# A change to a kernel

A Trainium2 kernel in raw Bass for eight cores. Each change is traced through the code before it is run; then its result is given, and at the end why.

## The inputs

From the reference program:

~~~python
kernel_name = 'mk_seq_postln_d1_jaxref_1024_0dbc5d'
def setup_inputs(seed: int = 0):
    np.random.seed(seed)
    _w = jnp.asarray
    def _L0_attn_setup():
        import jax, jax.numpy as jnp
        import numpy as np
        B, L, D, H = (4, 4096, 1024, 16)
        HD = D // H
        SCALE = 1.0 / np.sqrt(HD)
        key = jax.random.key(seed)
        ks = jax.random.split(key, 6)
        x = jax.random.normal(ks[0], (B, L, D), dtype=jnp.float32)
        Wqkv_w = jax.random.normal(ks[1], (3 * D, D), dtype=jnp.float32) * (1.0 / np.sqrt(D))
        Wqkv_b = jax.random.normal(ks[2], (3 * D,), dtype=jnp.float32) * 0.02
        out_w = jax.random.normal(ks[3], (D, D), dtype=jnp.float32) * (1.0 / np.sqrt(D))
        out_b = jax.random.normal(ks[4], (D,), dtype=jnp.float32) * 0.02
        gamma_raw = jax.random.uniform(ks[5], (H,), dtype=jnp.float32, minval=0.0, maxval=2.0)
        return {'x': x, 'Wqkv_w': Wqkv_w, 'Wqkv_b': Wqkv_b, 'out_w': out_w, 'out_b': out_b, 'gamma_raw': gamma_raw}
    _L0_attn_in = _L0_attn_setup()
    def _L0_ffn_setup():
        import jax, jax.numpy as jnp
        import numpy as np
        D_IN, D_HID = (1024, 4096)
        def _ternary(key, shape):
            return jax.random.randint(key, shape, -1, 2).astype(jnp.float32)
        def _tlin(x, w, s):
            return jnp.einsum('bsi,oi->bso', x, w) * s
        key = jax.random.key(seed)
        ks = jax.random.split(key, 12)
        inv = lambda fan: 1.0 / np.sqrt(fan).astype(np.float32)
        return {'x': jax.random.normal(ks[0], (4, 2048, D_IN), dtype=jnp.float32), 'w1_w': _ternary(ks[1], (D_HID, D_IN)), 'w1_s': jax.random.uniform(ks[2], (D_HID,), dtype=jnp.float32) * inv(D_IN), 'w2_w': _ternary(ks[3], (D_HID, D_IN)), 'w2_s': jax.random.uniform(ks[4], (D_HID,), dtype=jnp.float32) * inv(D_IN), 'h1_w': _ternary(ks[5], (D_HID, D_HID)), 'h1_s': jax.random.uniform(ks[6], (D_HID,), dtype=jnp.float32) * inv(D_HID), 'h2_w': _ternary(ks[7], (D_HID, D_HID)), 'h2_s': jax.random.uniform(ks[8], (D_HID,), dtype=jnp.float32) * inv(D_HID), 'w3_w': _ternary(ks[9], (D_IN, D_HID)), 'w3_s': jax.random.uniform(ks[10], (D_IN,), dtype=jnp.float32) * inv(D_HID)}
    _L0_ffn_in = _L0_ffn_setup()
    _d = {
        "L0_attn_x": _L0_attn_in["x"],
        "L0_attn_Wqkv_w": _L0_attn_in["Wqkv_w"],
        "L0_attn_Wqkv_b": _L0_attn_in["Wqkv_b"],
        "L0_attn_out_w": _L0_attn_in["out_w"],
        "L0_attn_out_b": _L0_attn_in["out_b"],
        "L0_attn_gamma_raw": _L0_attn_in["gamma_raw"],
        "L0_ffn_w1_w": _L0_ffn_in["w1_w"],
        "L0_ffn_w1_s": _L0_ffn_in["w1_s"],
        "L0_ffn_w2_w": _L0_ffn_in["w2_w"],
        "L0_ffn_w2_s": _L0_ffn_in["w2_s"],
        "L0_ffn_h1_w": _L0_ffn_in["h1_w"],
        "L0_ffn_h1_s": _L0_ffn_in["h1_s"],
        "L0_ffn_h2_w": _L0_ffn_in["h2_w"],
        "L0_ffn_h2_s": _L0_ffn_in["h2_s"],
        "L0_ffn_w3_w": _L0_ffn_in["w3_w"],
        "L0_ffn_w3_s": _L0_ffn_in["w3_s"],
    }
    _x0 = _d["L0_attn_x"]
    _d["L0_attn_x"] = jax.random.normal(jax.random.fold_in(jax.random.key(seed), 1), (8, 2048, 1024), dtype=_x0.dtype)
    del _x0
    return _d
~~~

## The kernel

This version passes the check below. Parts that the changes do not touch are left out, as marked.

~~~python
import numpy as np
from contextlib import ExitStack
import concourse.bass as bass
import concourse.mybir as mybir
from concourse.bass_utils import run_bass_kernel_spmd
F32 = mybir.dt.float32
BF16 = mybir.dt.bfloat16
AF = mybir.ActivationFunctionType
ALU = mybir.AluOpType
D = 1024
T = 2048
H = 16
TW = 512
NW = T // TW
NCORE = 8
NCH = T // 128
CF = {}
_o = 0
for _n, _w in (("qkb", 16), ("outb", 8), ("s1", 32), ("s2", 32), ("s1h", 32), ("s2h", 32), ("s3", 8),
               ("gam", 16), ("l0125", 1), ("eps", 1), ("emat", 128), ("tri", 128), ("t1m", 128), ("cvr", 64)):
    CF[_n] = (_o, _w)
    _o += _w
NCF = _o
LEAD = (0, 1, 1, 0)
FILLS = [[(2, 1, 2, 1)] * 4,
# ... lines 26 to 28 left out
PRE = 24
PRE_BANK = (3, 4, 7, 0, 1, 2, 5, 6)
def q_tiles(w):
    return [("qk", w, ot) for ot in range(8)]
def k_tiles(w):
    return [("qk", w, ot) for ot in range(8, 16)]
def v_tiles(w):
    return [("v", w, i) for i in range(8)]
def u_tiles(tb):
    return [("u", tb, ot, th, wi) for i in range(16) for ot in (i, i + 16) for th in range(2) for wi in range(2)]
B22, B11, T1, T4, T3, T7, T6 = range(7)
GROUPS = [("h1", m) for m in range(16)] + [("h2", m) for m in range(16)] + [("w3", m) for m in range(4)]
NG = len(GROUPS)
PLACE = {("h1", 0): (0, 1, 2, 3, 4, 5, 6), ("h2", 0): (7, 8, 2, 3, 4, 0, 1), ("w3", 0): (5, 6, 2, 3, 4, 7, 8),
         ("h1", 1): (2, 3, 4, 5, 6, 7, 8), ("h2", 1): (0, 1, 4, 5, 6, 2, 3), ("w3", 1): (7, 8, 4, 5, 6, 0, 1)}
ROWS_AT = {0: 0, 1: 2}
PLAIN = (16, 32)
NEXT = {"h1": "h2", "h2": "w3"}
def prod(tb, g, k=0):
    return tb * (NG * 7 + 2) + g * 7 + sum(x < g for x in PLAIN) + k
def seven(tb, g):
    return tb * (NG - 2) + g - sum(x < g for x in PLAIN)
PAIR_A = {0: ((2, 7), (3, 8), (1, 9)), 1: ((8, 7), (9, 2), (1, 3))}
ROUND = (0, 4, 5, 6)
def unit_of(tb, g, role):
    if role in ("A11", "A12", "A21"):
        if g == 0 and role == "A21":
            return 10
        return PAIR_A[tb][("A11", "A12", "A21").index(role)][g % 2]
    if g == 0 and role == "A22":
        return 11
    return ROUND[(g + ("A22", "S5", "S2", "S1").index(role)) % 4]
# ... lines 61 to 75 left out
    after = len(tiles)
# ... lines 77 to 84 left out
def panel_of(tile):
    tb, ot = tile[1:3]
    return tb * 32 + 2 * (ot % 16) + ot // 16
def build():
    nc = bass.Bass("TRN2", target_bir_lowering=False)
    def din(name, shape, dtype=F32):
        return nc.dram_tensor(name, list(shape), dtype, kind="ExternalInput").ap()
# ... lines 92 to 101 left out
    yT = nc.dram_tensor("yT", [D, T], F32, kind="ExternalOutput").ap()
    x1d = nc.dram_tensor("x1d", [128, 16384], BF16, kind="Internal").ap()
    spd = nc.dram_tensor("spd", [4, 128, 15, 1024], BF16, kind="Internal").ap()
    TILES, STEP0, AFTER, ENDS = tile_order()
    NT = len(TILES)
    AT = {t: d for d, t in enumerate(TILES)}
    RING = (6, 7, 0, 1, 2, 3, 4, 5)
    def bank_of(d):
        if d < PRE:
            return PRE_BANK[d % 8]
        if d < AFTER:
            return d % 3
        if d < ENDS[0]:
            return RING[(d - ENDS[0]) % 8]
        if d < ENDS[1]:
            return RING[(d - ENDS[0]) % 8]
        return RING[d - ENDS[1]]
    BANK = [bank_of(d) for d in range(NT)]
    USE = []
    seen = [0] * 8
    UEND = []
# ... lines 123 to 127 left out
    PFIRST, PLAST = {}, {}
# ... lines 129 to 132 left out
    PAIRS = [d for d in range(NT) if TILES[d][0] == "u" and TILES[d][4] == 1]
    PAIRNO = {d: j for j, d in enumerate(PAIRS)}
    with ExitStack() as ctx:
        e = ctx.enter_context
        R = e(nc.sbuf_tensor("R", [128, 65536], BF16))
        X1T = e(nc.sbuf_tensor("X1T", [128, 16384], BF16))
        PB = e(nc.sbuf_tensor("PB", [128, 16384], BF16))
        MB = e(nc.sbuf_tensor("MB", [128, 512], F32))
        VR = e(nc.sbuf_tensor("VR", [128, 512], F32))
        RS = e(nc.sbuf_tensor("RS", [128, 512], F32))
        TP = e(nc.sbuf_tensor("TP", [128, 1024], BF16))
        TMPA = e(nc.sbuf_tensor("TMPA", [128, 1024], F32))
        CFS = e(nc.sbuf_tensor("CFS", [128, NCF], F32))
        CBS = e(nc.sbuf_tensor("CBS", [128, 256], BF16))
        GROW = e(nc.sbuf_tensor("GROW", [128, 16], F32))
        LOGG = e(nc.sbuf_tensor("LOGG", [128, 16], F32))
        GCC = e(nc.sbuf_tensor("GCC", [128, 16], F32))
        PS = [e(nc.psum_tensor(f"PS{i}", [128, 512], F32)) for i in range(8)]
        def sem(name):
            return e(nc.semaphore(name))
# ... lines 153 to 164 left out
        p_pr = sem("p_pr")
        v_s, v_c, v_tu, v_t, v_r, v_ac, v_q = (
            sem("v_s"), sem("v_c"), sem("v_tu"), sem("v_t"), sem("v_r"), sem("v_ac"), sem("v_q"))
        s_c, s_g, s_q = sem("s_c"), sem("s_g"), sem("s_q")
        p_dn, p_sc, p_tr, p_y, p_kv = sem("p_dn"), sem("p_sc"), sem("p_tr"), sem("p_y"), sem("p_kv")
        ev = [sem(f"ev{i}") for i in range(8)]
        v_tab, v_qt, v_m, v_kw, v_sg, v_st = (
            sem("v_tab"), sem("v_qt"), sem("v_m"), sem("v_kw"), sem("v_sg"), sem("v_st"))
        v_sq, v_mrs, v_ap, v_nrm = sem("v_sq"), sem("v_mrs"), sem("v_ap"), sem("v_nrm")
        s_gate, s_tab, s_y, s_sb, s_rb, s_ln, s_rs = (
            sem("s_gate"), sem("s_tab"), sem("s_y"), sem("s_sb"), sem("s_rb"), sem("s_ln"), sem("s_rs"))
        def cf(name, i=0, n=None):
            o, w = CF[name]
            return CFS[:, o + i: o + i + (w if n is None else n)]
        IDENT = CBS[:, 0:128]
        ONESM = CBS[:, 128:256]
# ... lines 181 to 183 left out
        KT = PS[7][:].bitcast(BF16)
        SC = (PS[3], PS[4])
        YB, KVB = PS[5], PS[6]
        def qw(w, c, t0=0, n=512):
            o = (w % 2) * 12288 + c * 512 + t0
            return R0a[:, o:o + n]
        def kw(w, c, t0=0, n=512):
            o = (w % 2) * 12288 + 4096 + c * 512 + t0
            return R0a[:, o:o + n]
        def vw(w, tt, i0, n):
            o = (w % 2) * 12288 + 8192 + tt * 1024 + i0
            return R0a[:, o:o + n]
        def qtil(c, i0=0, n=1024):
            o = 24576 + (c % 2) * 1024 + i0
            return R0a[:, o:o + n]
        KTW = R0a[:, 26624:27648]
        def amat(g, i0=0, n=1024):
            o = 27648 + g * 1024 + i0
            return R0a[:, o:o + n]
        def sbt(c):
            o = 29696 + (c % 2) * 512
            return R0a[:, o:o + 512]
        SF = R0f[:, 15360:15872]
        GC = R0f[:, 15872:16384]
        def yw(w, c=0, n=512):
            o = (w % 2) * 4096 + c * 512
            return R1a[:, o:o + n]
        def r1(oc, n=512):
            return R1f[:, 4096 + oc * 512: 4096 + oc * 512 + n]
        def w2(c, o, n):
            return R1a[:, 16384 + c * 1024 + o: 16384 + c * 1024 + o + n]
        def qkwt(ot, c):
            o = (ot // 8) * 8192 + c * 1024 + (ot % 8) * 128
            return PB[:, o:o + 128]
        MSK = R1f[:, 12288:14336]
        DQ = R1f[:, 14336:15360]
        WUP = R1f[:, 15360:16384]
        def xs(slot, c, n=512):
            o = slot * 4096 + c * 512
            return X1T[:, o:o + n]
        Rf = Ra.bitcast(F32)
        ONESF = CFS[:, CF["tri"][0]:CF["tri"][0] + 128]
        def place(p, i0, n):
            if p < 7:
                return Ra[:, 0:57344].rearrange("p (i q) -> p i q", q=3584)[:, i0:i0 + n, p * 512:p * 512 + 512]
            return X1T[:, (p - 7) * 8192:(p - 6) * 8192].rearrange("p (i q) -> p i q", q=512)[:, i0:i0 + n, :]
        def opnd(kind, tb, o, i):
            p = PLACE[kind, tb][o]
            a = i * 3584 + p * 512
            return Ra[:, a:a + 512] if p < 7 else X1T[:, (p - 7) * 8192 + i * 512:(p - 7) * 8192 + i * 512 + 512]
        def unit(u, o=0, n=2048):
            if u < 8:
                return PB[:, u * 2048 + o:u * 2048 + o + n]
            return Ra[:, 57344 + (u - 8) * 2048 + o:57344 + (u - 8) * 2048 + o + n]
        def unit_f(u, j):
            a = 28672 + (u - 8) * 1024 + j * 512
            return Rf[:, a:a + 512]
        XU = (2, 3, 1, 0)
        def x1(tb, th, c):
            if tb == 0:
                return xs(th, c)
            q = th * 8 + c
            return unit(XU[q // 4], (q % 4) * 512, 512)
        def r2(n, oc):
            a = ((n % 2) * 8 + oc) * 1792 + ROWS_AT[(n - 4) // 2] * 256
            return Rf[:, a:a + 512]
        def ln_row(n, oc, m=512):
            return r1(oc, m) if n < 4 else r2(n, oc)
        def ln_b(n, oc, m=512):
            return xs(n, oc, m)
        def ln_q(n, oc, m=512):
            return yw(n, oc, m)
        def mean_of(n):
            return MB[:] if n < 4 else (unit_f(8, 0), unit_f(9, 1))[n % 2]
        def var_of(n):
            return VR[:] if n < 4 else (unit_f(8, 1), unit_f(10, 0))[n % 2]
        def rstd_of(n):
            return RS[:] if n < 4 else (unit_f(9, 0), unit_f(10, 1))[n % 2]
        ACC = (VR[:], RS[:])
        ACCQ = (unit_f(11, 0), unit_f(11, 1))
        SQ = TP[:].bitcast(F32)
        TB12, TB21 = TP[:, 0:512], TP[:, 512:1024]
        EB, CB, MC = TMPA[:, 0:512], TMPA[:, 512:1024], MB[:]
        def staged(g):
            return TP[:] if g == 0 else unit(10 + g % 2, 0, 1024)
        def banks(G):
            return [PS[3 * (G % 2) + i][:] for i in range(3)]
        def gh(tb, g):
            return tb * 32 + g
        def ln_src(n, oc):
            return AT[("op", n, oc)]
        def tmpa(j):
            return TMPA[:, (j % 2) * 512:(j % 2) * 512 + 512]
        def evac(d):
            return ev[BANK[d]], USE[d] + 1
# ... lines 279 to 283 left out
        block = e(nc.Block())
        @block.sync
        def _(q):
            q.dma_start(out=CFS[:], in_=cfp).then_inc(d_cf, 16)
            q.dma_start(out=CBS[:], in_=cbp).then_inc(d_cb, 16)
            q.wait_ge(d_xv[3], 32)
            q.dma_start(out=TMPA[:], in_=vb).then_inc(d_vb, 16)
            q.wait_ge(p_dn, PRE)
            for w in range(NW):
                for oc in range(8):
                    if w > 0:
                        q.wait_ge(v_nrm, 8 * (w - 1) + oc + 1)
                    q.dma_start(out=r1(oc), in_=xTr[:, oc, w * TW:(w + 1) * TW]).then_inc(d_xr, 16)
            for w in range(NW):
                q.wait_ge(v_nrm, 8 * (w + 1))
                q.dma_start(out=x1d[:, w * 4096:(w + 1) * 4096], in_=X1T[:, w * 4096:(w + 1) * 4096]).then_inc(d_xs, 16)
            def store_rows(n):
                for oc in range(8):
                    q.wait_ge(v_nrm, 8 * n + oc + 1)
                    q.dma_start(out=yTr[:, oc, (n - 4) * TW:(n - 3) * TW], in_=ln_row(n, oc)).then_inc(d_out, 16)
            q.wait_ge(d_xs, 64)
            for tb in range(2):
                for li, kind in enumerate(("h1", "h2")):
                    k = 2 * tb + li
                    for m in range(15):
                        q.wait_ge(s_g, 4 * gh(tb, 16 * li + m) + 2)
                        q.dma_start(out=spd[k, :, m, :], in_=staged(16 * li + m)).then_inc(d_sp[m % 2], 16)
                    q.wait_ge(d_sp[0], 16 * 8 * (k + 1))
                    q.wait_ge(d_sp[1], 16 * 7 * (k + 1))
                    for j, o in enumerate((T7, T6)):
                        q.wait_ge(p_pr, prod(tb, 16 * li + 15, j + 1))
                        q.dma_start(out=place(PLACE[NEXT[kind], tb][o], 0, 15),
                                    in_=spd[k, :, :, j * 512:(j + 1) * 512]).then_inc(d_rl[j], 16)
                for m in range(4):
                    if m > 0:
                        q.wait_ge(v_r, 16 * tb + 4 * m)
                    q.dma_start(out=unit(10).rearrange("p (w c t) -> p w c t", w=2, c=2),
                                in_=x1r[:, 2 * tb:2 * tb + 2, m::4, :]).then_inc(d_res, 16)
                if tb == 0:
                    for i, u in enumerate(XU):
                        q.wait_ge(p_pr, prod(0, 35, 1 if i == 3 else 0))
                        q.dma_start(out=unit(u), in_=x1d[:, 8192 + i * 2048:8192 + (i + 1) * 2048]).then_inc(d_xu, 16)
                store_rows(4 + 2 * tb)
                store_rows(5 + 2 * tb)
            q.wait_ge(d_out, 16 * 32)
        @block.gpsimd
        def _(g):
            def load_x(w):
                g.dma_start(out=X1T[:, w * 4096:(w + 1) * 4096].rearrange("p (c t) -> p c t", c=8),
                            in_=xTr[:, :, w * TW:(w + 1) * TW]).then_inc(d_x[w], 16)
            def load_w2(src, done):
                g.dma_start(out=R1a[:, 16384:24576].rearrange("p (c o) -> p c o", c=8), in_=src).then_inc(done, 16)
            def panel(n):
                tb, j = n // 32, n % 32
                if j >= 4:
                    g.wait_ge(p_dn, PLAST[n - 4] + 1)
                elif tb == 0:
                    g.wait_ge(p_dn, AT[("qk", 3, 15)] + 1)
                else:
                    g.wait_ge(p_pr, prod(0, 35, 2 + j))
                g.dma_start(out=unit(4 + n % 4), in_=w12[j // 2 + 16 * (j % 2)]).then_inc(d_wt[n % 4], 16)
            def block_of(kind, m, role):
                src, step = {"h1": (h1p, 16), "h2": (h2p, 16), "w3": (w3p, 4)}[kind]
                return src[m + (step if role[1] == "2" else 0)][:, 0:2048] if role[2] == "1" else \
                    src[m + (step if role[1] == "2" else 0)][:, 2048:4096]
            def load_block(tb, i, role):
                kind, m = GROUPS[i]
                g.dma_start(out=unit(unit_of(tb, i, role)), in_=block_of(kind, m, role)).then_inc(d_a[role][i % 2], 16)
            wv = wTr[:, :, 2048:3072]
            for c in range(8):
                g.dma_start(out=xs(0, c), in_=xTr[:, c, 0:TW]).then_inc(d_xv[c], 16)
                g.dma_start(out=w2(c, 0, 1024), in_=wv[:, c, :]).then_inc(d_xv[c], 16)
            for i, done in ((0, d_q), (1, d_k)):
                for j in range(4):
                    o = i * 8192 + j * 2048
                    g.dma_start(out=PB[:, o:o + 2048].rearrange("p (c o) -> p c o", c=2),
                                in_=wTr[:, 2 * j:2 * j + 2, i * 1024:(i + 1) * 1024]).then_inc(done[j], 16)
            for j in range(2):
                g.dma_start(out=X1T[:, 4096 + j * 2048:4096 + (j + 1) * 2048].rearrange("p (c t) -> p c t", c=4),
                            in_=xTr[:, 4 * j:4 * j + 4, TW:2 * TW]).then_inc(d_x1[j], 16)
            load_x(2)
            g.wait_ge(p_dn, AT[("v", 1, 7)] + 1)
            load_w2(outTr, d_ow)
            load_x(3)
            for w in (2, 3):
                g.wait_ge(p_dn, AT[("op", w - 2, 7)] + 1)
                load_w2(wv, d_vw)
                g.wait_ge(p_dn, AT[("v", w, 7)] + 1)
                load_w2(outTr, d_ow)
            for tb in range(2):
                for j in range(32):
                    if j == 24:
                        if tb == 0:
                            g.wait_ge(v_m, 2 * NCH)
                            g.wait_ge(v_qt, NCH)
                            g.wait_ge(v_kw, NCH)
                        else:
                            g.wait_ge(v_nrm, 48)
                        for role in ("A11", "A12", "A21", "A22"):
                            load_block(tb, 0, role)
                    panel(tb * 32 + j)
                g.wait_ge(p_dn, ENDS[tb])
                for role in ("A11", "A12", "A21"):
                    load_block(tb, 1, role)
                for i in range(1, NG):
                    if i > 1:
                        g.wait_ge(p_pr, prod(tb, i - 1))
                        for role in ("A11", "A12", "A21"):
                            load_block(tb, i, role)
                    g.wait_ge(p_pr, prod(tb, i - 1, 1))
                    load_block(tb, i, "A22")
        @block.tensor
        def _(t):
            def dense(d):
                tl = TILES[d]
                kind = tl[0]
                if kind == "u" and PFIRST[panel_of(tl)] == d:
                    k = panel_of(tl)
                    t.wait_ge(d_wt[k % 4], 16 * (k // 4 + 1))
                if ENDS[0] <= d < ENDS[0] + 8 and BANK[d] < 6:
                    t.wait_ge(v_r, 12 if BANK[d] < 3 else 16)
# ... lines 405 to 416 left out
                    w, tt, ih = tl[1], tl[2] // 2, tl[2] % 2
                    if tl[2] == 0 and w >= 2:
                        t.wait_ge(d_vw, 16 * (w - 1))
                    for c in range(8):
                        if tl[2] == 0 and w == 1 and c % 4 == 0:
                            t.wait_ge(d_x1[c // 4], 16)
                        mm = t.matmul(bank, xs(w, c)[:, tt * 128:tt * 128 + 128], w2(c, ih * 512, 512),
                                      start=(c == 0), stop=(c == 7))
                elif kind == "op":
                    w, oc = tl[1], tl[2]
                    if oc == 0:
                        t.wait_ge(s_y, 8 * (w + 1))
                        if w < 3:
                            t.wait_ge(d_ow, 16 * (w + 1))
                    for c in range(8):
                        mm = t.matmul(bank, w2(c, oc * 128, 128), yw(w, c), start=(c == 0), stop=(c == 7))
                elif kind in ("lm", "lq") and tl[1] >= 4:
                    n = tl[1]
                    t.wait_ge(v_ac if kind == "lm" else v_q, 14 * ((n - 4) // 2) + 13 + n % 2)
                    mm = t.matmul(bank, ONESF, (ACC if kind == "lm" else ACCQ)[n % 2], start=True, stop=True)
                elif kind in ("lm", "lq"):
                    n = tl[1]
                    t.wait_ge(s_rb, 8 * n + 8)
                    for c in range(8):
                        mm = t.matmul(bank, ONESM, ln_b(n, c) if kind == "lm" else ln_q(n, c),
                                      start=(c == 0), stop=(c == 7))
                else:
                    tb, ot, th, wi = tl[1:]
                    if tb == 0 and ot == 0 and th == 0 and wi == 0:
                        t.wait_ge(v_nrm, 16)
                    if tb == 1 and ot == 0 and th == 0 and wi == 0:
                        t.wait_ge(d_xu, 64)
                    k = panel_of(tl)
                    for c in range(8):
                        mm = t.matmul(bank, unit(4 + k % 4, wi * 1024 + c * 128, 128), x1(tb, th, c),
                                      start=(c == 0), stop=(c == 7))
                mm.then_inc(p_dn, 1)
            def scores(c, g):
                w, cl = c // 4, c % 4
                if 2 * c + g > 0:
                    t.wait_ge(v_m, 2 * c + g)
                for i in range(4):
                    for p0 in (0, 64):
                        mm = t.matmul(SC[p0 // 64][:, i * 128:i * 128 + 128],
                                      kw(w, 4 * g + i, cl * 128, 128)[p0:p0 + 64, :],
                                      qw(w, 4 * g + i, cl * 128, 128)[p0:p0 + 64, :],
                                      start=True, stop=True, tile_position=(p0, 0))
                mm.then_inc(p_sc, 1)
            def ktrans(c):
                if c == 0:
                    t.wait_ge(d_cb, 16)
                    for i in range(4, 8):
                        t.wait_ge(*evac(AT[("qk", 0, 8 + i)]))
                else:
                    t.wait_ge(v_kw, c)
                for pr in range(8):
                    mm = t.transpose(KT[:, pr * 128:pr * 128 + 128], kw(c // 4, pr, (c % 4) * 128, 128), IDENT)
                mm.then_inc(p_tr, 1)
            def yout(c, g):
                w, cl = c // 4, c % 4
                t.wait_ge(v_m, 2 * c + g + 1)
                t.wait_ge(v_qt, c + 1)
                if g == 0:
                    t.wait_ge(s_sb, c + 1)
                if 2 * c + g > 0:
                    t.wait_ge(s_y, 2 * c + g)
                for i in range(4):
                    pr = 4 * g + i
                    for p0 in (0, 64):
                        t.matmul(YB[p0:p0 + 64, i * 128:i * 128 + 128], sbt(c)[p0:p0 + 64, pr * 64:pr * 64 + 64],
                                 qtil(c, pr * 128, 128)[p0:p0 + 64, :], start=True, stop=False, tile_position=(p0, p0))
                    for p0 in (0, 64):
                        mm = t.matmul(YB[p0:p0 + 64, i * 128:i * 128 + 128], vw(w, cl, pr * 128 + p0, 64),
                                      amat(g, (p0 // 64 * 4 + i) * 128, 128), start=False, stop=True,
                                      tile_position=(0, p0))
                mm.then_inc(p_y, 1)
            def kvout(c):
                w, cl = c // 4, c % 4
                t.wait_ge(v_kw, c + 1)
                if c > 0:
                    t.wait_ge(v_st, c)
                for pr in range(8):
                    for p0 in (0, 64):
                        mm = t.matmul(KVB[p0:p0 + 64, pr * 64:pr * 64 + 64], KTW[:, pr * 128 + p0:pr * 128 + p0 + 64],
                                      vw(w, cl, pr * 128 + p0, 64), start=True, stop=True, tile_position=(0, p0))
                mm.then_inc(p_kv, 1)
            def first_round(r):
                for c in range(8):
                    if r == 0:
                        t.wait_ge(d_xv[c], 32)
                    elif c % 2 == 0:
                        t.wait_ge((d_q, d_k)[r - 1][c // 2], 16)
                    for i in range(8):
                        d = r * 8 + i
                        bank = PS[BANK[d]][:]
                        if c == 0 and r > 0:
                            t.wait_ge(ev[BANK[d]], USE[d])
                        if r == 0:
                            mm = t.matmul(bank, xs(0, c)[:, (i // 2) * 128:(i // 2) * 128 + 128],
                                          w2(c, (i % 2) * 512, 512), start=(c == 0), stop=(c == 7),
                                          skip_group_check=True)
                        else:
                            mm = t.matmul(bank, qkwt(r * 8 - 8 + i, c), xs(0, c), start=(c == 0), stop=(c == 7),
                                          skip_group_check=True)
                        if c == 7:
                            mm.then_inc(p_dn, 1)
            def banks_free(tb, g):
                if g < 2:
                    for i in range(3):
                        t.wait_ge(ev[3 * g + i], UEND[tb][3 * g + i])
                elif GROUPS[g - 2][0] == "w3":
                    t.wait_ge(v_r, 16 * tb + 4 * (g - 33))
                else:
                    t.wait_ge(s_g, 4 * (gh(tb, g) - 1))
            def products(tb, g):
                kind, m = GROUPS[g]
                n = seven(tb, g)
                Y, W, X = banks(g)
                banks_free(tb, g)
                for k, (bank, role, o) in enumerate(((Y, "S5", B22), (W, "S2", B11), (X, "S1", T1), (Y, "A22", T4),
                                                     (W, "A11", T3), (Y, "A12", T7), (W, "A21", T6))):
                    if k < 3:
                        t.wait_ge(v_s, 5 * n + k + 1)
                    elif k == 3:
                        t.wait_ge(v_c, 5 * n + 1)
                        t.wait_ge(d_a["A22"][g % 2], 16 * (18 * tb + g // 2 + 1))
                    elif k == 4:
                        t.wait_ge(d_a["A11"][g % 2], 16 * (18 * tb + g // 2 + 1))
                    elif k == 5:
                        t.wait_ge(v_c, 5 * n + 2)
                        t.wait_ge(v_s, 5 * n + 4)
                    else:
                        t.wait_ge(v_c, 5 * n + 3)
                        t.wait_ge(v_s, 5 * n + 5)
                    if g in (17, 33) and k >= 2:
                        t.wait_ge(v_t, 10 * tb + (5 if g == 33 else 0) + k - 1)
                    u = unit_of(tb, g, role)
                    for c in range(16):
                        if g == 0 and k == 0 and c in (0, 15):
                            t.wait_ge(v_tu, 16 * tb + 15 + c // 15)
                        mm = t.matmul(bank, unit(u, c * 128, 128), opnd(kind, tb, o, c), start=(c == 0 and k < 3),
                                      stop=(c == 15), skip_group_check=True)
                    mm.then_inc(p_pr, 1)
            def plain(tb, g):
                kind, m = GROUPS[g]
                hh = gh(tb, g)
                Y, W, X = banks(g)
                Z = PS[6][:]
                banks_free(tb, g)
                t.wait_ge(ev[6], UEND[tb][6])
                for role in ("A11", "A21", "A12", "A22"):
                    t.wait_ge(d_a[role][g % 2], 16 * (18 * tb + g // 2 + 1))
                for k, (bank, role, o) in enumerate(((Y, "A11", B11), (Z, "A21", B11), (X, "A12", B22), (W, "A22", B22),
                                                     (Y, "A12", T7), (Z, "A22", T7), (X, "A11", T6), (W, "A21", T6))):
                    u = unit_of(tb, g, role)
                    if k == 0:
                        t.wait_ge(s_g, 4 * (hh - 1))
                    elif k in (4, 6):
                        t.wait_ge(d_rl[k // 2 - 2], 16 * (2 * tb + g // 16))
                    for c in range(16):
                        if k == 0 and c == 15:
                            t.wait_ge(s_g, 4 * hh)
                        mm = t.matmul(bank, unit(u, c * 128, 128), opnd(kind, tb, o, c), start=(c == 0 and k < 4),
                                      stop=(c == 15), skip_group_check=True)
                    mm.then_inc(p_pr, 1)
            def group(tb, g):
                if g in PLAIN:
                    plain(tb, g)
                else:
                    products(tb, g)
            for r in range(3):
                first_round(r)
            for w in range(NW):
                d = STEP0[w]
                for d in range(d, d + LEAD[w]):
                    dense(d)
                d = STEP0[w] + LEAD[w]
                if w == 0:
                    for i in range(4):
                        t.wait_ge(*evac(AT[("qk", 0, 8 + i)]))
                else:
                    for i in (5, 6, 7):
                        t.wait_ge(*evac(AT[("qk", w, 8 + i)]))
                for cl in range(4):
                    c = 4 * w + cl
                    n0, n1, n2, n3 = FILLS[w][cl]
                    scores(c, 0)
                    ktrans(c)
# ... lines 605 to 616 left out
                    d += 1
            t.wait_ge(v_m, 2 * NCH)
            t.wait_ge(s_y, 2 * NCH)
            t.wait_ge(v_st, NCH)
# ... lines 621 to 632 left out
        def _(v):
# ... lines 634 to 689 left out
            def sum_s5(tb, g):
                v.wait_ge(d_a["A11"][g % 2], 16 * (18 * tb + g // 2 + 1))
                v.wait_ge(d_a["A12"][g % 2], 16 * (18 * tb + g // 2 + 1))
                if g > 0:
                    v.wait_ge(p_pr, prod(tb, g - 1, 2))
                v.tensor_tensor(unit(unit_of(tb, g, "S5")), unit(unit_of(tb, g, "A11")), unit(unit_of(tb, g, "A12")),
                                ALU.add).then_inc(v_s, 1)
            def sum_s2(tb, g):
                v.wait_ge(d_a["A21"][g % 2], 16 * (18 * tb + g // 2 + 1))
                v.wait_ge(d_a["A22"][g % 2], 16 * (18 * tb + g // 2 + 1))
                if g > 0:
                    v.wait_ge(p_pr, prod(tb, g - 1, 3))
                v.tensor_tensor(unit(unit_of(tb, g, "S2")), unit(unit_of(tb, g, "A21")), unit(unit_of(tb, g, "A22")),
                                ALU.add).then_inc(v_s, 1)
            def sum_s1(tb, g):
                if g > 0:
                    v.wait_ge(p_pr, prod(tb, g - 1, 6 if g - 1 in PLAIN else 4))
                v.tensor_tensor(unit(unit_of(tb, g, "S1")), unit(unit_of(tb, g, "A11")), unit(unit_of(tb, g, "A22")),
                                ALU.add).then_inc(v_s, 1)
            def differences(tb, g):
                a12, a21 = unit(unit_of(tb, g, "A12")), unit(unit_of(tb, g, "A21"))
                v.tensor_tensor(a12, unit(unit_of(tb, g, "A22")), a12, ALU.subtract).then_inc(v_s, 1)
                v.tensor_tensor(a21, unit(unit_of(tb, g, "A11")), a21, ALU.subtract).then_inc(v_s, 1)
            def sum_t1(tb, g):
                p = PLACE[GROUPS[g][0], tb]
                v.wait_ge(s_g, 4 * gh(tb, g))
                v.tensor_tensor(place(p[T1], 0, 8), place(p[B11], 0, 8), place(p[B22], 0, 8), ALU.add)
                v.tensor_tensor(place(p[T1], 8, 8), place(p[B11], 8, 8), place(p[B22], 8, 8), ALU.add).then_inc(v_t, 1)
            def diff_t4(tb, g):
                p = PLACE[GROUPS[g][0], tb]
                v.wait_ge(d_rl[0], 16 * (2 * tb + g // 16))
                v.tensor_tensor(place(p[T4], 0, 8), place(p[B11], 0, 8), place(p[T7], 0, 8), ALU.subtract)
                v.tensor_tensor(place(p[T4], 8, 8), place(p[B11], 8, 8), place(p[T7], 8, 8), ALU.subtract
                                ).then_inc(v_t, 1)
            def diff_t3(tb, g):
                p = PLACE[GROUPS[g][0], tb]
                v.wait_ge(d_rl[1], 16 * (2 * tb + g // 16))
                v.tensor_tensor(place(p[T3], 0, 8), place(p[B22], 0, 8), place(p[T6], 0, 8), ALU.subtract)
                v.tensor_tensor(place(p[T3], 8, 8), place(p[B22], 8, 8), place(p[T6], 8, 8), ALU.subtract
                                ).then_inc(v_t, 1)
            def sum_t7(tb, g):
                p = PLACE[GROUPS[g][0], tb]
                v.wait_ge(p_pr, prod(tb, g, 6))
                v.wait_ge(v_t, 10 * tb + 5 * (g // 16 - 1) + 2)
                v.tensor_tensor(place(p[T7], 0, 8), place(p[T7], 0, 8), place(p[B22], 0, 8), ALU.add)
                v.tensor_tensor(place(p[T7], 8, 8), place(p[T7], 8, 8), place(p[B22], 8, 8), ALU.add).then_inc(v_t, 1)
            def sum_t6(tb, g):
                p = PLACE[GROUPS[g][0], tb]
                v.wait_ge(p_pr, prod(tb, g, 8))
                v.wait_ge(v_t, 10 * tb + 5 * (g // 16 - 1) + 3)
                v.tensor_tensor(place(p[T6], 0, 8), place(p[B11], 0, 8), place(p[T6], 0, 8), ALU.add)
                v.tensor_tensor(place(p[T6], 8, 8), place(p[B11], 8, 8), place(p[T6], 8, 8), ALU.add).then_inc(v_t, 1)
            def row_of(tb, m, k):
                return ((4 + 2 * tb, m + 4), (5 + 2 * tb, m), (4 + 2 * tb, m), (5 + 2 * tb, m + 4))[k]
            def residual(tb, m, k, src):
                n, oc = row_of(tb, m, k)
                o = ((n % 2) * 2 + (oc >= 4)) * 512
                if k == 0:
                    v.wait_ge(d_res, 16 * (4 * tb + m + 1))
                v.scalar_tensor_tensor(r2(n, oc), src, cf("s3", oc, 1), unit(10, o, 512), ALU.mult, ALU.add
                                       ).then_inc(v_r, 1)
                if m > 0 or k >= 2:
                    v.wait_ge(v_r, 16 * tb + 4 * m + k + 1)
                    if m == 0:
                        n0, oc0 = row_of(tb, 0, k - 2)
                        v.tensor_tensor(ACC[n % 2], r2(n0, oc0), r2(n, oc), ALU.add).then_inc(v_ac, 1)
                    else:
                        v.wait_ge(v_ac, 14 * tb + 2 + 4 * (m - 1) + k - (2 if k >= 2 else 0) + 0)
                        v.tensor_tensor(ACC[n % 2], ACC[n % 2], r2(n, oc), ALU.add).then_inc(v_ac, 1)
            def squares(tb, m, k):
                n, oc = row_of(tb, m, k)
                if m == 0 and k < 2:
                    return
                done = 14 * tb + (4 * m + k - 2)
                v.wait_ge(s_q, 16 * tb + 4 * m + k + 1)
                if done - 14 * tb >= 2:
                    v.wait_ge(v_q, done - 1)
                v.tensor_tensor(ACCQ[n % 2], ACCQ[n % 2], SQ, ALU.add).then_inc(v_q, 1)
            def plain_out(tb, g):
                kind, m = GROUPS[g]
                Y, W, X = banks(g)
                sum_t1(tb, g)
                sum_s5(tb, g + 1)
                sum_s2(tb, g + 1)
                diff_t4(tb, g)
                diff_t3(tb, g)
                if kind == "w3":
                    v.wait_ge(p_pr, prod(tb, g, 6))
                    v.wait_ge(d_sp[0], 16 * 8 * (2 * tb + 2))
                    v.wait_ge(d_sp[1], 16 * 7 * (2 * tb + 2))
                    residual(tb, m, 0, PS[6][:])
                sum_s1(tb, g + 1)
                sum_t7(tb, g)
                if kind == "w3":
                    v.wait_ge(p_pr, prod(tb, g, 7))
                    residual(tb, m, 1, X)
                    residual(tb, m, 2, Y)
                    v.wait_ge(p_pr, prod(tb, g, 8))
                    residual(tb, m, 3, W)
                    squares(tb, m, 2)
            def combos(tb, g):
                kind, m = GROUPS[g]
                n = seven(tb, g)
                Y, W, X = banks(g)
                nxt = g + 1 < NG
                if g > 0:
                    differences(tb, g)
                if g - 1 in PLAIN:
                    sum_t6(tb, g - 1)
                if kind == "w3":
                    squares(tb, m - 1, 3)
                v.wait_ge(p_pr, prod(tb, g, 2))
                v.wait_ge(s_c, 2 * n + 1)
                v.tensor_tensor(EB, W, EB, ALU.add).then_inc(v_c, 1)
                v.wait_ge(p_pr, prod(tb, g, 4))
                v.wait_ge(v_c, 5 * n + 1)
                if kind != "w3" and gh(tb, g) > 0:
                    v.wait_ge(s_g, 4 * (gh(tb, g) - 1) + 1)
                v.tensor_tensor(CB, EB, Y, ALU.subtract).then_inc(v_c, 1)
                if kind == "w3":
                    v.wait_ge(v_c, 5 * n + 2)
                    residual(tb, m, 0, CB)
                if nxt and g + 1 not in PLAIN:
                    sum_s5(tb, g + 1)
                v.wait_ge(p_pr, prod(tb, g, 5))
                v.tensor_tensor(EB, EB, W, ALU.subtract).then_inc(v_c, 1)
                if kind == "w3":
                    v.wait_ge(v_c, 5 * n + 3)
                    residual(tb, m, 1, EB)
                    squares(tb, m, 0)
                if nxt and g + 1 not in PLAIN:
                    sum_s2(tb, g + 1)
                    sum_s1(tb, g + 1)
                v.wait_ge(p_pr, prod(tb, g, 6))
                v.wait_ge(s_c, 2 * n + 2)
                v.tensor_tensor(Y, MC, Y, ALU.subtract).then_inc(v_c, 1)
                if kind == "w3":
                    v.wait_ge(v_c, 5 * n + 4)
                    residual(tb, m, 2, Y)
                    squares(tb, m, 1)
                v.wait_ge(p_pr, prod(tb, g, 7))
                v.tensor_tensor(W, MC, W, ALU.subtract).then_inc(v_c, 1)
                if kind == "w3":
                    v.wait_ge(v_c, 5 * n + 5)
                    residual(tb, m, 3, W)
                    squares(tb, m, 2)
                    if m == 3:
                        squares(tb, m, 3)
            def group_out(tb, g):
                if g in PLAIN:
                    plain_out(tb, g)
                else:
                    combos(tb, g)
            def mean_rstd(n):
                v.wait_ge(s_rs, n + 1)
                v.tensor_mul(mean_of(n), mean_of(n), rstd_of(n)).then_inc(v_mrs, 1)
            def apply(n, a, b):
                for oc in range(a, b):
                    v.tensor_mul(ln_row(n, oc), ln_row(n, oc), rstd_of(n)).then_inc(v_ap, 1)
                v.wait_ge(v_mrs, n + 1)
                for oc in range(a, b):
                    v.wait_ge(v_ap, 8 * n + oc + 1)
                    v.tensor_sub(xs(n, oc) if n < 4 else ln_row(n, oc), ln_row(n, oc), mean_of(n)).then_inc(v_nrm, 1)
            def qscale(c):
                w, cl = c // 4, c % 4
                if cl == 0 and w == 0:
                    v.wait_ge(s_tab, 2)
                if cl == 0:
                    for ot in (1, 3, 5, 7) if w == 0 else (5, 6, 7):
                        v.wait_ge(*evac(AT[("qk", w, ot)]))
                if c >= 2:
                    v.wait_ge(p_y, 2 * c - 2)
                src = R0a[:, (w % 2) * 12288:(w % 2) * 12288 + 4096].rearrange("p (c t) -> p c t", c=8)
                v.tensor_tensor(qtil(c).rearrange("p (c t) -> p c t", c=8), src[:, :, cl * 128:cl * 128 + 128],
                                DQ.rearrange("p (c t) -> p c t", c=8), ALU.mult).then_inc(v_qt, 1)
            def mask(c, g):
                v.wait_ge(p_sc, 2 * c + g + 1)
                v.tensor_tensor(amat(g, 0, 512), SC[0][:], MSK[:, g * 1024:g * 1024 + 512], ALU.mult)
                v.tensor_tensor(amat(g, 512, 512), SC[1][:], MSK[:, g * 1024 + 512:g * 1024 + 1024], ALU.mult
                                ).then_inc(v_m, 1)
            def kscale(c):
                v.wait_ge(p_tr, c + 1)
                if c > 0:
                    v.wait_ge(p_kv, c)
                v.tensor_tensor(KTW[:, 0:512], KT[:, 0:512], WUP[:, 0:512], ALU.mult)
                v.tensor_tensor(KTW[:, 512:1024], KT[:, 512:1024], WUP[:, 512:1024], ALU.mult).then_inc(v_kw, 1)
            def state_decay(c):
                if c > 0:
                    v.wait_ge(v_st, c)
                v.wait_ge(s_sb, c + 1)
                v.tensor_mul(SF, SF, GC).then_inc(v_sg, 1)
            def state_add(c):
                v.wait_ge(p_kv, c + 1)
                v.wait_ge(v_sg, c + 1)
                v.tensor_tensor(SF, SF, KVB[:], ALU.add).then_inc(v_st, 1)
# ... lines 885 to 890 left out
            for h in range(H):
                p0 = (h % 2) * 64
                v.tensor_copy(GC[p0:p0 + 64, (h // 2) * 64:(h // 2) * 64 + 64],
                              GCC[p0:p0 + 64, h:h + 1].broadcast_to((64, 64)))
            v.wait_ge(s_tab, 2)
            o = CF["tri"][0]
# ... lines 897 to 937 left out
            def first_sums(tb, tl):
                if tl == ("u", tb, 30, 1, 1):
                    sum_s5(tb, 0)
                elif tl == ("u", tb, 15, 1, 1):
                    sum_s2(tb, 0)
                elif tl == ("u", tb, 31, 1, 1):
                    sum_s1(tb, 0)
                    differences(tb, 0)
# ... lines 946 to 979 left out
        def _(s):
# ... lines 981 to 1004 left out
            def stat_src(n, k):
                s.wait_ge(*evac(ln_src(n, 2 * k)))
                s.wait_ge(*evac(ln_src(n, 2 * k + 1)))
                s.copy(ln_b(n, 2 * k, 1024), ln_row(n, 2 * k, 1024)).then_inc(s_rb, 1)
                s.wait_ge(p_dn, AT[("op", n, 7)] + 1)
                s.activation(ln_q(n, 2 * k, 1024), ln_row(n, 2 * k, 1024), AF.Square).then_inc(s_rb, 1)
            def rstd(n):
                s.wait_ge(*evac(AT[("lq", n)]))
                s.activation(var_of(n), var_of(n), AF.Ln, bias=cf("eps")).then_inc(s_ln, 1)
                s.wait_ge(s_ln, n + 1)
                s.activation(rstd_of(n), var_of(n), AF.Exp, scale=-0.5).then_inc(s_rs, 1)
            def square_row(tb, m, k):
                n, oc = ((4 + 2 * tb, m + 4), (5 + 2 * tb, m), (4 + 2 * tb, m), (5 + 2 * tb, m + 4))[k]
                s.wait_ge(v_r, 16 * tb + 4 * m + k + 1)
                if m == 0 and k < 2:
                    dst = ACCQ[n % 2]
                else:
                    dst = SQ
                    done = 14 * tb + 4 * m + k - 2
                    if done > 0:
                        s.wait_ge(v_q, done)
                s.activation(dst, r2(n, oc), AF.Square).then_inc(s_q, 1)
# ... lines 1027 to 1048 left out
            def group_copies(tb, g):
                kind, m = GROUPS[g]
                n = seven(tb, g)
                hh = gh(tb, g)
                Y, W, X = banks(g)
# ... lines 1054 to 1059 left out
                else:
                    s.wait_ge(s_g, 4 * (hh - 1) + 2)
                s.copy(EB, Y).then_inc(s_c, 1)
                if kind == "w3":
                    square_row(tb, m - 1, 3)
                s.wait_ge(p_pr, prod(tb, g, 3))
                if n > 0:
                    s.wait_ge(v_c, 5 * n)
                if g == 0:
                    s.wait_ge(v_nrm, (32, 48)[tb])
                s.copy(MC, X).then_inc(s_c, 1)
            def group_out(tb, g):
                kind, m = GROUPS[g]
                Y, W, X = banks(g)
                if g not in PLAIN:
                    group_copies(tb, g)
                if kind == "w3":
                    for k in range(3 if m < 3 else 4):
                        square_row(tb, m, k)
                elif g in PLAIN:
                    gelus(tb, g, ((p_pr, prod(tb, g, 6), PS[6][:]), (p_pr, prod(tb, g, 7), X), (p_pr, prod(tb, g, 7), Y),
                                  (p_pr, prod(tb, g, 8), W)))
                else:
                    n = 5 * seven(tb, g)
                    gelus(tb, g, ((v_c, n + 2, CB), (v_c, n + 3, EB), (v_c, n + 4, Y), (v_c, n + 5, W)))
            def y_store(c, g):
                w, cl = c // 4, c % 4
                s.wait_ge(p_y, 2 * c + g + 1)
                dst = yw(w, 4 * g, 2048).rearrange("p (c t) -> p c t", c=4)[:, :, cl * 128:cl * 128 + 128]
                s.copy(dst, YB[:].rearrange("p (c t) -> p c t", c=4)).then_inc(s_y, 1)
            def state_cast(c):
                s.wait_ge(v_st, c + 1)
                s.copy(sbt(c + 1), SF).then_inc(s_sb, 1)
# ... lines 1093 to 1098 left out
            for h in range(H):
                p0, pr = (h % 2) * 64, h // 2
                o = ((pr // 4) * 2 + h % 2) * 512 + (pr % 4) * 128
                s.activation(MSK[:, o:o + 128], cf("emat"), AF.Exp, scale=LOGG[:, h:h + 1])
                s.activation(DQ[p0:p0 + 64, pr * 128:pr * 128 + 128], cf("t1m")[p0:p0 + 64, :], AF.Exp,
                             scale=LOGG[p0:p0 + 64, h:h + 1])
                op = s.activation(WUP[:, h * 64:h * 64 + 64], cf("cvr"), AF.Exp, scale=LOGG[:, h:h + 1],
                                  bias=cf("l0125"))
# ... lines 1107 to 1166 left out
def _panels(w):
    O, I = w.shape
    no, ni = O // 128, I // 128
    return np.ascontiguousarray(w.reshape(no, 128, ni, 128).transpose(0, 3, 2, 1)).reshape(no, 128, I)
def _colvec(v):
    return np.ascontiguousarray(v.reshape(-1, 128).T)
# ... lines 1173 to 1213 left out
~~~

## The check

Each version is built for the chip and then run in the instruction-level simulator with its race detector on. The run must end, and the outputs must be finite and agree with the reference within bounds. A version can fail by a data race, a semaphore race, a deadlock, NaN or inf, wrong values, a read of memory that it has not written, or a refusal by the build. The simulator fills memory that was never written with NaN and refuses most reads of bytes that still belong to an earlier tile. The race detector takes semaphore waits and drains, with what follows from them, as order. Queue order serves between TensorE's matmuls and transposes, except in the row-tile case below; on another engine it does not order a compute instruction's write after an earlier compute instruction's read, whatever the distance. It also counts as data races, when nothing orders them, two engines on one PSUM bank and 32-partition quadrant, reads included; two matmuls from different row tiles of one tiling mode into one bank and quadrant; and two Pool instructions in which different Q7 cores both read or both write the same 16 partitions, the cores being counted from each operand's start partition. A wait on an engine's compute instruction covers its earlier compute instructions. Most reads of SBUF or PSUM bytes last written under another tensor's name are refused, padding included.

## Change 1, to the kernel above

~~~diff
--- before.py
+++ after.py
@@ -341,6 +341,7 @@
                     g.wait_ge(p_dn, AT[("qk", 3, 15)] + 1)
                 else:
                     g.wait_ge(p_pr, prod(0, 35, 2 + j))
+                    g.wait_ge(v_s, 5 * seven(1, 0))
                 g.dma_start(out=unit(4 + n % 4), in_=w12[j // 2 + 16 * (j % 2)]).then_inc(d_wt[n % 4], 16)
             def block_of(kind, m, role):
                 src, step = {"h1": (h1p, 16), "h2": (h2p, 16), "w3": (w3p, 4)}[kind]
@@ -474,7 +475,6 @@
                 mm.then_inc(p_tr, 1)
             def yout(c, g):
                 w, cl = c // 4, c % 4
-                t.wait_ge(v_m, 2 * c + g + 1)
                 t.wait_ge(v_qt, c + 1)
                 if g == 0:
                     t.wait_ge(s_sb, c + 1)
@@ -484,11 +484,15 @@
                     pr = 4 * g + i
                     for p0 in (0, 64):
                         t.matmul(YB[p0:p0 + 64, i * 128:i * 128 + 128], sbt(c)[p0:p0 + 64, pr * 64:pr * 64 + 64],
-                                 qtil(c, pr * 128, 128)[p0:p0 + 64, :], start=True, stop=False, tile_position=(p0, p0))
+                                 qtil(c, pr * 128, 128)[p0:p0 + 64, :], start=(i == 0), stop=False,
+                                 tile_position=(p0, p0), skip_group_check=True)
+                t.wait_ge(v_m, 2 * c + g + 1)
+                for i in range(4):
+                    pr = 4 * g + i
                     for p0 in (0, 64):
                         mm = t.matmul(YB[p0:p0 + 64, i * 128:i * 128 + 128], vw(w, cl, pr * 128 + p0, 64),
-                                      amat(g, (p0 // 64 * 4 + i) * 128, 128), start=False, stop=True,
-                                      tile_position=(0, p0))
+                                      amat(g, (p0 // 64 * 4 + i) * 128, 128), start=False, stop=(i == 3),
+                                      tile_position=(0, p0), skip_group_check=True)
                 mm.then_inc(p_y, 1)
             def kvout(c):
                 w, cl = c // 4, c % 4
@@ -538,9 +542,10 @@
                     if k < 3:
                         t.wait_ge(v_s, 5 * n + k + 1)
                     elif k == 3:
-                        t.wait_ge(v_c, 5 * n + 1)
+                        t.wait_ge(s_c, 2 * n + 1)
                         t.wait_ge(d_a["A22"][g % 2], 16 * (18 * tb + g // 2 + 1))
                     elif k == 4:
+                        t.wait_ge(v_c, 5 * n + 1)
                         t.wait_ge(d_a["A11"][g % 2], 16 * (18 * tb + g // 2 + 1))
                     elif k == 5:
                         t.wait_ge(v_c, 5 * n + 2)
@@ -769,9 +774,9 @@
                 kind, m = GROUPS[g]
                 Y, W, X = banks(g)
                 sum_t1(tb, g)
+                diff_t4(tb, g)
                 sum_s5(tb, g + 1)
                 sum_s2(tb, g + 1)
-                diff_t4(tb, g)
                 diff_t3(tb, g)
                 if kind == "w3":
                     v.wait_ge(p_pr, prod(tb, g, 6))
@@ -794,13 +799,13 @@
                 nxt = g + 1 < NG
                 if g > 0:
                     differences(tb, g)
-                if g - 1 in PLAIN:
-                    sum_t6(tb, g - 1)
                 if kind == "w3":
                     squares(tb, m - 1, 3)
                 v.wait_ge(p_pr, prod(tb, g, 2))
                 v.wait_ge(s_c, 2 * n + 1)
                 v.tensor_tensor(EB, W, EB, ALU.add).then_inc(v_c, 1)
+                if g - 1 in PLAIN:
+                    sum_t6(tb, g - 1)
                 v.wait_ge(p_pr, prod(tb, g, 4))
                 v.wait_ge(v_c, 5 * n + 1)
                 if kind != "w3" and gh(tb, g) > 0:
~~~

### Trace

1. Hunks in order.
 - `panel`: for tb 1, j<4, an extra wait on `v_s` before units 4..7 are overwritten.
 - `yout`: the `v_m` wait moves below the four state-matmul pairs. Starts become `i == 0`, stops `i == 3`, on YB (bank 5).
 - `products`: k=3 (bank Y) waits `s_c` 2n+1; `v_c` 5n+1 moves to k=4 (bank W).
 - `plain_out`: `diff_t4` goes ahead of `sum_s5`/`sum_s2`.
 - `combos`: `sum_t6` goes behind the EB add.

2. Panel count. `seven(1, 0)` = 34, so the wait is `v_s` ≥ 170. Tb 0 has 36−2 sevens groups with five increments each (S5, S2, S1, two differences), which is 170. The last is in `differences(0, 35)`, the first work of `combos(0, 35)`, and needs no tb 1 panel. Increments 171 on come from `first_sums` and then the groups of tb 1, later on the same Vector queue. There is no cycle and no ambiguous count.

3. Why it matters: does the panel overwrite units still being read? For g=35, ROUND gives A22 = unit 6, S5 = 0, S2 = 4, S1 = 5; PAIR_A gives A11 = unit 7. Panels j=0..3 write 4, 5, 6, 7 after products 2, 3, 4, 5. `differences` reads A22 and A11 on Vector. Product 4 no longer implies `v_c` 5n+1, hence no longer implies those reads. `g.wait_ge(v_s, 5 * seven(1, 0))` closes it.

4. Other users of the weakened product 4: `sum_s1(g+1)` writes ROUND[(g+4)%4], the A22 unit of g, which `differences(g)` read on the same engine. Queue order alone does not order that write. In `combos`, `v.wait_ge(v_c, 5 * n + 1)` runs earlier on Vector, and that EB add follows `differences`, so the wait covers the reads. Product 5 also now waits for `v_c` 5n+1. The block loads use products 0 and 1 of i−1, and XU uses 0 and 1 of group 35; neither leaned on k=3.

5. Banks in `products`. At k=3 the accumulation into Y needs Scalar's `s.copy(EB, Y)` done; that is the first of two `s_c` increments per group, so 2n+1 is exact. Vector's EB add reads W, another bank, and k=4, which writes W, still waits `v_c` 5n+1. X at k=2 is untouched. The Trainium skill's PSUM page makes a bank and quadrant the unit of collision, so Y against W is clean.

6. `plain_out`, g=16: does `diff_t4` meet live data? `sum_t1` has waited `s_g` ≥ 64 at tb 0, so group 15's gelus are done, and its products with them: T4 (place 3) has no TensorE reader left. B11 is written by then, and the reloaded blocks of T7, 0 to 14, are covered by `d_rl[0]`. That reload depends on `s_g`, `d_sp` and `p_pr` of group 15, none needing S5 of 17. For g=32 the same holds with `s_g` 128; tb 1 uses place 5. `v_t` order stays T1, T4, T3, T7, T6.

7. `combos(17)`: the EB add needs products 1 and 2, which carry no `v_t` wait. Then `sum_t6` gives `v_t` 5, wanted by k=6 only; k=4 wants `v_c` 5n+1 and `v_t` 3. No cycle. `sum_t6` still waits product 8 of the plain group and `v_t` 3. At g=33, `squares(tb, 0, 3)` still precedes the EB add, depending on Scalar's row after its EB copy. The later reads of B11 are ordered before its reuse through k=6's `v_t` wait.

8. `yout` bits. At i=0, p0=0 clears quadrants 0-1 of bank 5, and p0=64 clears 2-3. For i=1..3 the columns have clear bits, so start=False overwrites and sets them. The value matmuls then add. The PSUM page gives first-matmul-only start for disjoint columns as a working idiom. Row tiles (0,0) and (64,64) write different quadrants, and the full-row (0,p0) matmuls follow as before in a different tiling mode.

9. `yout` without `v_m` first: is YB free at c=0, g=0, where no `s_y` wait applies? Bank 5 was last used by d=22, the tile qk 14 (PRE_BANK[6]=5). `ktrans(0)` waits `evac` of qk 12..15 before it, which closes that. Later trips wait `s_y` 2c+g. `sbt` has `s_sb`, `qtil` has `v_qt`; `amat` and `vw` are read only below `v_m`. All matmuls still precede `p_y`.

10. `dense`, `group_copies` and `gelus` are partly left out; no printed line ties them to the removed orders. The riskiest access is panel 2's or 3's DMA over units 6 and 7, closed by the `v_s` 170 wait; next is the shared-bank start in `yout`, closed by step 8. The forecast is a pass.

Verdict before the run: it passes the check (chance of passing: 88 in 100).

### Result

The version passed the check. It also gave the right result on a Trainium2 chip.

## Why change 1 passed

A near version failed with a data race:

~~~text
RaceCondition: Single-core race (core 0)
WRITE(PB) without proper synchronization with prior op READ(PB) which is DVE instruction #844, but this WRITE is only synchronized with DVE instructions through #839. The current op is SDMA packets on SWDGE queue 0 (qPoolDynamic) engines 0,1,2,3,4,5,6,7,8,9,10,11,12,13,14,15 (#211 on engine 0).
Prior Instruction I-16982 : DVE TensorTensor out=[dt.bfloat16@R_set+57344:[[65536, 128], [1, 2048]]] in=[dt.bfloat16@PB_set+12288:[[16384, 128], [1, 2048]], dt.bfloat16@R_set+57344:[[65536, 128], [1, 2048]]] op=AluOpType.subtract  update:S[v_s]++1
[cut]
~~~

From that version to this one:

~~~diff
--- before.py
+++ after.py
@@ -342,4 +342,5 @@
                 else:
                     g.wait_ge(p_pr, prod(0, 35, 2 + j))
+                    g.wait_ge(v_s, 5 * seven(1, 0))
                 g.dma_start(out=unit(4 + n % 4), in_=w12[j // 2 + 16 * (j % 2)]).then_inc(d_wt[n % 4], 16)
             def block_of(kind, m, role):
~~~

The riskiest spot is the `w12` panel load that refills unit 6 for the second token block. In group 35 of block 0, unit 6 is A22 (`ROUND[(35 + 0) % 4]`), and `differences(0, 35)` reads it on Vector.

Panel j=2 waits `prod(0, 35, 4)`. The old k=3 wait, `v_c` 5n+1, made that product follow Vector's EB add, and a wait on that add covers the earlier differences. The new k=3 wait, `s_c` 2n+1, shows Scalar's `s.copy(EB, Y)` and what that copy followed, which does not include the differences. The `v_s` waits ahead of product 4 reach 5n+3, which stops at `sum_s1`.

The added `g.wait_ge(v_s, 5 * seven(1, 0))` is 5 × 34 = 170. That is block 0's last `v_s` increment, given by the second subtract of group 35.

The near version lacks only this line. Its message names a Vector subtract that reads PB at 12288 (6 × 2048, unit 6) and R at 57344 (unit 8, A12 of group 35); its PB bytes are then written over by a Pool-queue DMA. The rule is the check's: only semaphore waits and drains, with what follows from them, order a DMA after that read.

Product 5 regains `v_c` 5n+1, so unit 7 is covered twice.

The trace in hindsight. The forecast was right. Step 3 decided it: product 4 "no longer implies `v_c` 5n+1", and the 170 wait closes the reads of A22. The near run confirms that hazard for unit 6. Recounted: 34 × 5 = 170; units 6, 0, 4, 5 for A22, S5, S2, S1; bank 5 for d=22.

The pass settles, for the simulator, the shared start in `yout`, the moved `diff_t4` and the moved `sum_t6`; the separate chip result was also right. Step 10 set aside `dense`, `group_copies` and `gelus` as partly left out, yet steps 6 and 7 lean on unprinted parts of the last two: that `s_g` 64 follows the writes of B11, and that `s.copy(EB, Y)` needs no product past the first. The pass agrees with both.

To carry over. When a TensorE wait is swapped for a weaker one, list every load or other write that uses that product's count as proof that another engine has finished reading, and check that each is still ordered after those reads, by its own wait or by what follows from another wait.
